# A change to a kernel

A Trainium2 kernel in raw Bass. Each change is traced through the code before it is run; then its result is given, and at the end why.

## The inputs

The reference program's inputs, by name, type and shape:

~~~text
x: float32 [8, 1024, 256]
adj: float32 [8, 1024, 1024]
L0_gnn_W_q: float32 [256, 256]
L0_gnn_b_q: float32 [256]
L0_gnn_W_k: float32 [256, 256]
L0_gnn_b_k: float32 [256]
L0_gnn_W_v: float32 [256, 256]
L0_gnn_b_v: float32 [256]
L0_gnn_w_g: float32 [512]
L0_gnn_b_g: float32 []
L1_gnn_fc_w: float32 [256, 256]
L1_gnn_fc_b: float32 [256]
L1_gnn_q_w: float32 [1, 256]
L1_gnn_q_b: float32 [1]
L1_gnn_k_w: float32 [1, 256]
L1_gnn_k_b: float32 [1]
L2_gnn_Wq: float32 [256, 256]
L2_gnn_bq: float32 [256]
L2_gnn_Wk: float32 [256, 256]
L2_gnn_bk: float32 [256]
L2_gnn_Wv: float32 [256, 256]
L2_gnn_bv: float32 [256]
L2_gnn_Wo: float32 [256, 256]
L2_gnn_bo: float32 [256]
L2_gnn_g1: float32 [256]
L2_gnn_b1: float32 [256]
L2_gnn_g2: float32 [256]
L2_gnn_b2: float32 [256]
L2_gnn_Wf1: float32 [256, 1024]
L2_gnn_bf1: float32 [1024]
L2_gnn_Wf2: float32 [1024, 256]
L2_gnn_bf2: float32 [256]
L3_gnn_Wq: float32 [256, 256]
L3_gnn_bq: float32 [256]
L3_gnn_Wk: float32 [256, 256]
L3_gnn_bk: float32 [256]
L3_gnn_Wv: float32 [256, 256]
L3_gnn_bv: float32 [256]
L3_gnn_Wo: float32 [256, 256]
L3_gnn_bo: float32 [256]
L3_gnn_gamma: float32 [256]
L3_gnn_beta: float32 [256]
~~~

## The kernel

This version passes the check below. Parts that the changes do not touch are left out, as marked.

~~~python
from contextlib import ExitStack
import concourse.bass as bass
from concourse import mybir
P = 128
B, N, D = 8, 1024, 256
H = 8
HD = D // H
F = 4 * D
NT = N // P
DC = D // P
FC = F // P
HG = 4
UNITS = H * NT
GROUPS = UNITS // 8
PAIRS = GROUPS // 2
HALF = 512
LAG = 3
PROBS = 4
SCALE = float(HD) ** -0.5
LN_EPS = 1e-5
# ... lines 21 to 30 left out
STACK = [0, 2, 3]
LAST_STEP = 8 * (GROUPS - 1) + 22
class Ring:
    def __init__(self, banks):
        self.banks, self.index, self.owner, self.nth, self.count = banks, {}, [], [], {"act": 0, "dve": 0, "lo": 0}
        self.lo_done, self.hi_done, self.slots = {}, {}, []
    def add(self, key, owner, split=False):
        self.index[key] = len(self.owner)
        self.owner.append(owner)
        self.count[owner] += 1
        if split:
            self.lo_done[key] = len(self.lo_done) + 1
            if owner == "act":
                self.slots.append(key)
            else:
                self.hi_done[key] = self.count[owner]
        self.nth.append(self.lo_done[key] if owner == "lo" else self.count[owner])
# ... lines 48 to 55 left out
def turn_ring():
    ring = Ring(3)
    def attention(a):
        for s in range(LAST_STEP + 1):
            u = s - LAG
            if 0 <= u < UNITS:
                ring.add((a, "P", u, 0), "act")
                ring.add((a, "P", u, 1), "dve")
            if s >= 20 and (s - 20) % 8 == 0:
                ring.add((a, "O", (s - 20) // 8), "dve")
            if a and s >= 29 and (s - 29) % 16 == 0:
                ring.add((a, "T", (s - 29) // 16), "act")
            if a and s >= 30 and (s - 30) % 16 == 0:
                ring.add((a, "W", (s - 30) // 16), "dve")
    attention(0)
    for t in range(NT):
        ring.add(("gat", t, 0), "act")
        ring.add(("gat", t, 1), "dve")
# ... lines 74 to 86 stand in the diff
def first_ring():
    ring = Ring(4)
    projections(ring, 0)
# ... lines 90 to 109 stand in the diff
    return ring
COLS = {}
_at = 0
for _name, _n in (("bq0", DC), ("bk0", DC), ("bq1", DC), ("bk1", DC), ("bq2", DC), ("bk2", DC), ("g1", DC),
# ... lines 114 to 116 left out
    COLS[_name] = _at
    _at += _n
NCOLS = _at
def graph_layers(nc, t):
    ctx = ExitStack()
    def sb(name, shape, dt=F32):
        return ctx.enter_context(nc.sbuf_tensor(name, shape, dt))
    def sem(name):
        return ctx.enter_context(nc.semaphore(name))
    ident = sb("ident", [P, P])
    vec = sb("vec", [P, NCOLS])
    w_qkv = [sb(f"w_qkv{a}", [P, 3, 2, DC, D], F16) for a in range(3)]
    w_o = [None] + [sb(f"w_o{a}", [P, DC, D]) for a in (1, 2)]
    w_fc = sb("w_fc", [P, 2, DC, D], F16)
    w_up = sb("w_up", [P, 2, DC, F], F16)
    w_down = sb("w_down", [P, 2, FC, D], F16)
    rows = sb("rows", [P, 11, D])
    R_BV, R_BO, R_BF2, R_GAMMA, R_BETA, R_WGA, R_FCB, R_QW = (0, 1, 2), (None, 3, 4), 5, 6, 7, 8, 9, 10
    wide_wg = sb("wide_wg", [P, 2, DC, P], F16)
    wide_kw = sb("wide_kw", [P, DC, P])
    x_sb = sb("x_sb", [P, NT, D])
    ring_adj = sb("ring_adj", [P, 4, N])
# ... lines 139 to 142 left out
    v_sb = sb("v_sb", [P, NT, D])
    col_row = sb("col_row", [P, N])
# ... lines 145 to 150 left out
    xT = flat[:, 0:DC * N].bitcast(F16).rearrange("p (s c n) -> p s c n", s=2, c=DC)
    x_next = ring_adj[:, 0:2, :].rearrange("p s (t d) -> p (s t) d", d=D)
    normed = flat[:, 2048:4096].rearrange("p (t d) -> p t d", t=NT)
    wide_slots = flat[:, 4096:6144].rearrange("p (i n) -> p i n", i=4)
    parts = flat[:, 6144:10240].bitcast(F16).rearrange("p (w s g n) -> p w s g n", w=2, s=2, g=2)
    products = flat[:, 2048:4096].rearrange("p (t d) -> p t d", t=NT)
    featT = flat[:, 10240:12288].rearrange("p (c n) -> p c n", c=DC)
    gat_pt = flat[:, 12288:14336].rearrange("p (b m n) -> p b m n", b=2, m=NT)
    y_sb = flat[:, 14336:16384].rearrange("p (t d) -> p t d", t=NT)
    act_up = flat[:, 8192:16384].bitcast(F16).rearrange("p (s f n) -> p s f n", s=2, f=FC)
# ... lines 161 to 163 left out
    row_add = small[:, 152:160]
    stats = small[:, 160:208].rearrange("p (t s) -> p t s", t=NT)
    mean_var = small[:, 208:224].rearrange("p (t s) -> p t s", t=NT)
    var_eps, rstd = small[:, 224:232], small[:, 232:240]
    low_units = sb("low_units", [P, PROBS])
    bank_sc = ctx.enter_context(nc.psum_tensor("bank_sc", [P, 4, HALF], F32))
    bank_tr = ctx.enter_context(nc.psum_tensor("bank_tr", [P, 3, HALF], F32))
    bank_o = ctx.enter_context(nc.psum_tensor("bank_o", [P, 2 * P], F32))
    def col(name, c=0):
        return vec[:, COLS[name] + c:COLS[name] + c + 1]
# ... lines 174 to 212 left out
        def _(sp):
            for dst, src in loads:
                sp.dma_start(dst, src).then_inc(w_in, 16)
            sp.wait_ge(w_in, 16 * len(loads))
        @block.gpsimd
        def _(pool):
            pool.memset(ident[:, :], 0.0).then_inc(id_zero, 1)
            pool.wait_ge(id_zero, 1)
            pool.affine_select(out=ident[:, :], in_=ident[:, :], compare_op=ALU.not_equal, fill=1.0, base=0,
                               pattern=[[-1, P]], channel_multiplier=1).then_inc(id_ready, 1)
        @block.tensor
        def _(pe):
            pe.wait_ge(id_ready, 1)
            pe.wait_ge(w_in, 16 * len(loads))
            for i in range(len(turned)):
                if i >= 4:
                    pe.wait_ge(w_copied, i - 3)
                for ci in range(DC):
                    for co in range(DC):
                        last = pe.transpose(bank_sc[:, i % 4, (ci * DC + co) * P:(ci * DC + co + 1) * P],
                                            raw[:, i, co, ci * P:(ci + 1) * P], ident[:, :])
                last.then_inc(w_turned, 1)
        @block.scalar
        def _(act):
            act.wait_ge(w_in, 16 * len(loads))
            for _, staged, (hi, _) in straight:
                act.activation(hi, staged, ACT.Copy).then_inc(w_hi, 1)
# ... lines 240 to 268 left out
    turn, dense = turn_ring(), dense_ring()
    parts_out = [sem("q_parts_out"), sem("k_parts_out")]
    x_in, x_res_in = sem("x_in"), sem("x_res_in")
    adj_in = [sem(f"adj_in{i}") for i in range(4)]
    cat_in = [sem(f"cat_in{g}") for g in range(2)]
    y_out = sem("y_out")
# ... lines 275 to 281 stand in the diff
    v_stats, v_normed, v_leaky = sem("v_stats"), sem("v_normed"), sem("v_leaky")
# ... lines 283 to 289 stand in the diff
    late_cat, late_sems = sem("late_cat"), []
    late_sems += [late_cat, x_res_in, y_out]
    X_DONE = [GROUPS, GROUPS + NT, GROUPS + NT + PAIRS, GROUPS + NT + 2 * PAIRS, GROUPS + NT + 3 * PAIRS]
    exps_before = [0, UNITS + NT, 2 * UNITS + NT]
    v_low_before = exps_before
    pvs_before = [0, GROUPS + NT, 2 * GROUPS + NT]
    def unit(u):
        p, g, n, j = u // 16, u // 8 % 2, u // 4 % 2, u % 4
        return p, g, n, HG * g + j, 2 * p + n
    def turned_by(a, group, owner):
# ... lines 300 to 311 stand in the diff
    def x_of(item):
        return t["x"][item].rearrange("o (t p) d -> p (o t) d", p=P)
# ... lines 314 to 320 stand in the diff
                for r, part in enumerate(order):
                    sp.dma_start(cat[32 * r:32 * r + 32, HG * g:HG * g + HG, :],
                                 spill[w, g, part].rearrange("(j d) n -> d j n", j=HG)).then_inc(done[g], 16)
    STACK_DMAS = 8
    def sp_layer0(sp, item, st):
# ... lines 326 to 331 left out
        sp_stack_parts(sp, st.ring, 0, st.stacks, (cat_in[0], late_cat))
    def sp_layer0_end(sp, st):
# ... lines 334 to 366 stand in the diff
            last = pe.matmul(out, lhs(l, c), rhs(r, c), start=(k == 0), stop=(k == len(steps) - 1))
        return last
    def pe_product(pe, ring, key, lhs, rhs, chunks=DC):
        pe_accumulate(pe, pe_bank(pe, ring, key), lhs, rhs, chunks).then_inc(pe_dense, 1)
    def pe_rows_product(pe, ring, key, lhs, rhs, chunks=DC):
        out = pe_bank(pe, ring, key)
# ... lines 373 to 392 stand in the diff
    def act_evacuate(act, ring, key, dst, func=ACT.Copy, **kw):
        act.wait_ge(pe_dense, ring.filled(key))
        act.activation(dst, bank_sc[:, ring.bank(key), :], func, **kw).then_inc(dense_free["act"], 1)
    def act_split(act, ring, key, hi, func=ACT.Copy, **kw):
# ... lines 397 to 403 left out
        act.wait_ge(pe_dense, ring.filled(key))
        act.activation(hi, bank_sc[:, ring.bank(key), :], func, **kw)
        act.activation(wide_slots[:, k % 4, :], bank_sc[:, ring.bank(key), :], func, **kw
                       ).then_inc(dense_free["act"], 1)
# ... lines 408 to 433 stand in the diff
    class Own:
        def __init__(self, dve):
            self.dve, self.n = dve, 0
        def mark(self, ins):
            self.n += 1
            ins.then_inc(v_own, 1)
        def wait(self):
            self.dve.wait_ge(v_own, self.n)
# ... lines 442 to 444 left out
    def dve_split(dve, ring, key, hi, lo):
        if key in ring.hi_done:
            dve.wait_ge(a_hi, ring.hi_done[key])
            whole = bank_sc[:, ring.bank(key), :]
        else:
# ... lines 450 to 466 stand in the diff
        dve.tensor_tensor(v_sb[:, 2 * i:2 * i + 2, :],
# ... lines 468 to 480 stand in the diff
            sp.dma_start(x_next, x_of(slice(0, 1))).then_inc(x_in, 16)
            sp.dma_start(x_sb[:, :, :], x_of(slice(0, 1))).then_inc(x_res_in, 16)
# ... lines 483 to 495 stand in the diff
            act_layer0_start(act, before_loop)
            act_layer0_end(act, before_loop)
        @block.vector
        def _(dve):
            own = Own(dve)
            dve_layer0_start(dve, own, before_loop)
            dve_layer0_end(dve, before_loop)
# ... lines 503 to 507 left out
    with nc.Fori(0, B) as b:
        next_item = bass.ds((b + 1) % B, 1)
        with nc.Block() as block:
# ... lines 511 to 536 left out
            def _(pool):
                def clip(i):
                    tile = ring_adj[:, i % 4, :]
                    pool.wait_ge(adj_in[i % 4], 16 * (i // 4))
                    pool.tensor_scalar(tile, tile, ADJ_MIN, None, ALU.max).then_inc(p_clip, 1)
# ... lines 542 to 548 stand in the diff
                        pool.tensor_scalar(tile, tile, 1.0, -NEG_INF, ALU.subtract, ALU.mult).then_inc(p_bias, 1)
                        return
                    k, gate = i - 2 * NT, col_row[:, :]
# ... lines 552 to 555 left out
                    pool.tensor_scalar(gate, tile, 0.75, 0.25, ALU.mult, ALU.add).then_inc(p_gate, 1)
                    pool.wait_ge(p_gate, 3 * k + 1)
                    pool.tensor_scalar(gate, gate, GATE_MIN, None, ALU.max).then_inc(p_gate, 1)
                    pool.tensor_scalar(tile, tile, 2.0, -1.0, ALU.mult, ALU.add).then_inc(p_gate, 1)
# ... lines 560 to 581 stand in the diff
                    p, g, n, h, tile = unit(u)
                    if a == 0 and u == 8:
# ... lines 584 to 603 left out
                def attention(a, meanwhile=None):
                    for s in range(LAST_STEP + 1):
# ... lines 606 to 640 left out
                        if a and s >= 29 and (s - 29) % 16 == 0:
# ... lines 642 to 646 left out
                            for c in range(DC):
                                for n in range(2):
                                    last = pe.transpose(bank_tr[:, turn.bank(key), (2 * c + n) * P:(2 * c + n + 1) * P],
                                                        o_nat[:, n, c * P:(c + 1) * P], ident[:, :])
                            last.then_inc(pe_turn, 1)
                        if a and s >= 30 and (s - 30) % 16 == 0:
# ... lines 653 to 656 left out
                            for n in range(2):
                                for c in range(DC):
                                    last = pe.matmul(bank_tr[:, turn.bank(key), n * D:(n + 1) * D],
# ... lines 660 to 684 stand in the diff
                        turn_probs(("gat", s), probs[:, s % PROBS, :], s)
                    n = s - 1
                    if n >= 0:
                        for i in range(2):
                            k = turn.index[("gat", n, i)]
                            pe.wait_ge(turn_free[turn.owner[k]], turn.nth[k])
                        if n == 0:
                            pe.wait_ge(dense_free["dve"], dense.nth[dense.index[(1, "feat", 3)]])
                            pe.wait_ge(dense_free["act"], dense.nth[dense.index[(1, "k", 1)]])
                        if n >= 4:
                            pe.wait_ge(v_x, X_DONE[0] + n - 3)
                        for m in range(NT):
# ... lines 697 to 722 stand in the diff
                    tile = ring_adj[:, i % 4, :]
                    if i < NT:
                        if i >= 4:
                            act.wait_ge(adj_in[i % 4], 16 * (i // 4))
# ... lines 727 to 736 left out
                def attention(a, meanwhile=None):
                    first = STACK[a] * NT
                    for s in range(LAST_STEP + 1):
# ... lines 740 to 762 left out
                        if a and s >= 29 and (s - 29) % 16 == 0:
                            pair = (s - 29) // 16
                            if pair >= 1:
# ... lines 766 to 780 stand in the diff
                    if s < NT:
                        if s >= PROBS:
                            act.wait_ge(pe_turn, turn.filled(("gat", s - PROBS, 1)))
                        act.activation(probs[:, s % PROBS, :], col_row[:, :], ACT.Identity,
                                       bias=row_add[:, s:s + 1]).then_inc(a_line, 1)
                    n = s - 1
                    if 0 <= n < NT:
                        act.wait_ge(v_leaky, n + 1)
                        act.activation(probs[:, n % PROBS, :], probs[:, n % PROBS, :], ACT.Exp, scale=-1.0,
                                       bias=low2[:, n:n + 1], accum_out=sums[:, n:n + 1]).then_inc(a_exp, 1)
                    n = s - 2
                    if n >= 0:
# ... lines 793 to 811 stand in the diff
                act_layer0_end(act, in_loop)
            @block.vector
            def _(dve):
                own = Own(dve)
# ... lines 816 to 830 left out
                def finish(a, group):
# ... lines 832 to 839 left out
                    ins = dve.tensor_tensor(
# ... lines 841 to 865 left out
                def attention(a, meanwhile=None):
                    for s in range(LAST_STEP + 1):
                        if s < UNITS:
                            biased(a, s)
                        u = s - LAG
                        if 0 <= u < UNITS:
                            group = u // 8
                            if u % 8 == 0 and group >= 2:
                                dve.wait_ge(pe_pv, pvs_before[a] + group - 1)
# ... lines 875 to 880 stand in the diff
                            finish(a, (s - 20) // 8)
                        if a and s >= 30 and (s - 30) % 16 == 0:
                            project_out(a, (s - 30) // 16)
                def row_stats(tiles):
                    for i in tiles:
                        own.mark(dve.bn_stats(stats[:, i, :], x_sb[:, i, :]))
# ... lines 887 to 919 stand in the diff
                        dve.wait_ge(a_line, s + 1)
                        dve.wait_ge(p_bias, NT + s - 1)
                        dve.tensor_tensor_reduce(buf, buf, ring_adj[:, s % 4, :], -1.0, BIG, ALU.add, ALU.min,
# ... lines 923 to 929 left out
                    if 0 <= n < NT:
                        if n >= 2:
                            dve.wait_ge(pe_pv, GROUPS + n - 1)
                        take_turned(("gat", n, 1), gat_pt[:, n % 2, 4:8, :])
                    n = s - 4
                    if 0 <= n < NT:
                        dve.wait_ge(a_exp, UNITS + n + 1)
                        link(dve.reciprocal(recip[:, n:n + 1], sums[:, n:n + 1]))
                        dve.wait_ge(pe_pv, GROUPS + n + 1)
                        dve.scalar_tensor_tensor(out=x_sb[:, n, :], in0=bank_sc[:, n % 4, 0:D],
                                                 scalar=recip[:, n:n + 1], in1=x_sb[:, n, :], op0=ALU.mult,
                                                 op1=ALU.add).then_inc(v_x, 1)
# ... lines 942 to 960 stand in the diff
                    dve.tensor_tensor(xs, xs, bank_sc[:, dense.bank(("ffn", "down", i)), :].rearrange(
# ... lines 962 to 973 stand in the diff
    nc.sync.wait_ge(x_res_in, 16)
# ... lines 975 to 997 left out
~~~

## The check

Each version is built for the chip and then run in the instruction-level simulator with its race detector on. The run must end, and the outputs must be finite and agree with the reference within bounds. A version can fail by a data race, a semaphore race, a deadlock, NaN or inf, wrong values, a read of memory that it has not written, or a refusal by the build. The simulator fills memory that was never written with NaN and refuses most reads of bytes that still belong to an earlier tile.

## Change 1, to the kernel above

~~~diff
--- before.py
+++ after.py
@@ -74,13 +74,22 @@
     attention(1)
     attention(2)
     return ring
+QK = [(0, 0, 0), (0, 1, 0), (0, 0, 1), (0, 1, 1), (1, 0, 0), (1, 0, 1), (1, 1, 0), (1, 1, 1)]
+UP = [(f, h) for h in range(2) for f in range(FC)]
 def projections(ring, layer):
-    for i in range(4):
-        ring.add((layer, "xT", i), "act" if layer == 2 else "lo", split=True)
+    def x_half(h):
+        for i in (2 * h, 2 * h + 1):
+            ring.add((layer, "xT", i), "act" if layer == 2 else "lo", split=True)
+    x_half(0)
     if layer == 0:
+        x_half(1)
         for i in range(2):
             ring.add((0, "c", i), "act")
+    if layer == 3:
+        ring.add(("ffn", "down", 3), "dve")
     for i in range(8):
+        if layer and i == 2:
+            x_half(1)
         ring.add((layer, "qk", i), "act", split=True)
     for i in range(4):
         ring.add((layer, "v", i), "dve")
@@ -90,20 +99,27 @@
     return ring
 def dense_ring():
     ring = Ring(4)
-    for i in range(4):
-        ring.add((1, "xT", i), "lo", split=True)
-    for i in range(4):
+    for h in range(2):
+        for i in (2 * h, 2 * h + 1):
+            ring.add((1, "xT", i), "lo", split=True)
+        if h == 0:
+            for i in range(2):
+                ring.add((1, "feat", i), "dve")
+        for c in range(DC):
+            ring.add((1, "featT", c, h), "act")
+    ring.add((1, "k", 0), "act")
+    for i in (2, 3):
         ring.add((1, "feat", i), "dve")
-    for i in range(4):
-        ring.add((1, "featT", i), "act")
-    for i in range(2):
-        ring.add((1, "k", i), "act")
+    ring.add((1, "k", 1), "act")
     projections(ring, 2)
-    for i in range(4):
+    for i in (0, 1):
         ring.add(("ffn", "xT", i), "act", split=True)
     for i in range(2 * FC):
+        if i == 4:
+            for x in (2, 3):
+                ring.add(("ffn", "xT", x), "act", split=True)
         ring.add(("ffn", "up", i), "act", split=True)
-    for i in range(4):
+    for i in range(3):
         ring.add(("ffn", "down", i), "dve")
     projections(ring, 3)
     projections(ring, 0)
@@ -275,7 +291,7 @@
     pe_dense, pe_scores, pe_turn, pe_pv = sem("pe_dense"), sem("pe_scores"), sem("pe_turn"), sem("pe_pv")
     dense_free = {"act": sem("dense_free_act"), "dve": sem("dense_free_dve")}
     turn_free = {"act": sem("turn_free_act"), "dve": sem("turn_free_dve")}
-    a_hi = sem("a_hi")
+    a_hi, v_bias = sem("a_hi"), sem("v_bias")
     v_low, v_lo, v_x, v_rowadd, v_own = (sem("v_low"), sem("v_lo"), sem("v_x"),
                                                     sem("v_rowadd"), sem("v_own"))
     dense_free["lo"] = v_lo
@@ -283,7 +299,7 @@
     a_exp, a_ln, a_o, a_line = sem("a_exp"), sem("a_ln"), sem("a_o"), sem("a_line")
     p_gate = sem("p_gate")
     p_clip, p_own, p_bias, p_rstd = sem("p_clip"), sem("p_own"), sem("p_bias"), sem("p_rstd")
-    batch_sems = [p_gate, *parts_out, x_in, *adj_in, *cat_in, pe_dense, pe_scores, pe_turn, pe_pv,
+    batch_sems = [v_bias, p_gate, *parts_out, x_in, *adj_in, *cat_in, pe_dense, pe_scores, pe_turn, pe_pv,
                   dense_free["act"], dense_free["dve"],
                   *turn_free.values(), a_hi, v_low, v_lo, v_x, v_rowadd, v_own, v_stats, v_normed, v_leaky,
                   a_exp, a_ln, a_o, a_line, p_clip, p_own, p_bias, p_rstd]
@@ -300,12 +316,10 @@
         return max(turn.nth[turn.index[(a, "P", u, i)]] for u in range(8 * group, 8 * group + 8) for i in range(2)
                    if turn.owner[turn.index[(a, "P", u, i)]] == owner)
     class Stage:
-        def __init__(self, ring, stacks, rowadd, adj, ln, own, bias):
-            self.ring, self.stacks, self.rowadd = ring, stacks, rowadd
-            self.adj, self.ln, self.own, self.bias = adj, ln, own, bias
-    before_loop = Stage(first_ring(), stacks=0, rowadd=0, adj=0, ln=0, own=0, bias=0)
-    in_loop = Stage(dense, stacks=2, rowadd=1, adj=4 * NT // 4 - 1, ln=3 * NT - 2, own=NT - 2,
-                    bias=3 * NT - 2)
+        def __init__(self, ring, stacks, rowadd, adj, ln):
+            self.ring, self.stacks, self.rowadd, self.adj, self.ln = ring, stacks, rowadd, adj, ln
+    before_loop = Stage(first_ring(), stacks=0, rowadd=0, adj=0, ln=0)
+    in_loop = Stage(dense, stacks=2, rowadd=1, adj=NT - 1, ln=3 * NT - 2)
     def sp_load_adj(sp, item, i):
         sp.dma_start(ring_adj[:, i % 4, :], t["adj"][item, (i % NT) * P:(i % NT + 1) * P, :].rearrange(
             "o p m -> p (o m)")).then_inc(adj_in[i % 4], 16)
@@ -314,7 +328,7 @@
     def sp_stack_parts(sp, ring, layer, stacks, done):
         for g in range(2):
             for w in range(2):
-                sp.wait_ge(v_lo, ring.lo_done[layer, "qk", 4 * g + 2 * w + 1])
+                sp.wait_ge(v_lo, max(ring.lo_done[layer, "qk", i] for i in range(8) if QK[i][0:2] == (g, w)))
                 sp.dma_start(spill[w, g].rearrange("s p n -> p s n"), parts[:, w, :, g, :]).then_inc(parts_out[w], 16)
             for w, (cat, order) in enumerate(((q_cat, (0, 0, 1, 1)), (k_cat, (0, 1, 0, 1)))):
                 sp.wait_ge(parts_out[w], 16 * (2 * stacks + g + 1))
@@ -334,33 +348,25 @@
         for i in range(4):
             sp.wait_ge(adj_in[i], 16 * (st.adj + 1))
         sp.wait_ge(cat_in[0], 16 * STACK_DMAS * (st.stacks + 1))
-    def pool_soul_bias(pool, n, ln, own):
+    def pool_soul_bias(pool, n):
         tile = ring_adj[:, n % 4, :]
-        pool.wait_ge(a_ln, ln)
+        pool.wait_ge(a_ln, n - 1)
         pool.tensor_tensor(tile, tile, col_row[:, :], ALU.add).then_inc(p_own, 1)
-        pool.wait_ge(p_own, own)
+        pool.wait_ge(p_own, n - 1)
         pool.tensor_scalar(tile, tile, row_add[:, n:n + 1], None, ALU.add).then_inc(p_bias, 1)
-    def pool_layer0(pool, st):
-        pool.wait_ge(dense_free["act"], st.ring.nth[st.ring.index[(0, "c", 1)]])
-        pool.wait_ge(v_rowadd, st.rowadd + 1)
-        for n in range(2):
-            pool_soul_bias(pool, n, st.ln + n + 1, st.own + n + 1)
     def pe_bank(pe, ring, key):
         ring.wait_free(pe, key, dense_free)
         return bank_sc[:, ring.bank(key), :]
-    def pe_turn_x(pe, ring, layer, src, ready=None):
-        for i in range(4):
-            if ready is not None:
-                ready(i // 2)
+    def pe_turn_x(pe, ring, layer, src, h):
+        for i in (2 * h, 2 * h + 1):
             out = pe_bank(pe, ring, (layer, "xT", i))
             for q in range(4):
                 last = pe.transpose(out[:, q * P:(q + 1) * P],
                                     src[:, 4 * (i // 2) + q, (i % 2) * P:(i % 2 + 1) * P], ident[:, :])
             last.then_inc(pe_dense, 1)
     TERMS = ((0, 0), (0, 1), (1, 0))
-    def pe_xT_there(pe, ring, layer, halves=(0, 1)):
-        for h in halves:
-            pe.wait_ge(v_lo, ring.lo_done[layer, "xT", 2 * h + 1])
+    def pe_xT_there(pe, ring, layer, h):
+        pe.wait_ge(v_lo, ring.lo_done[layer, "xT", 2 * h + 1])
     def pe_accumulate(pe, out, lhs, rhs, chunks):
         steps = [(c, l, r) for c in range(chunks) for l, r in TERMS]
         for k, (c, l, r) in enumerate(steps):
@@ -373,20 +379,26 @@
         for n in range(2):
             last = pe_accumulate(pe, out[:, n * D:(n + 1) * D], lambda s, c: lhs(n, s, c), rhs, chunks)
         last.then_inc(pe_dense, 1)
-    def pe_project(pe, ring, a):
+    def pe_qk(pe, ring, a, pieces):
         layer, w = STACK[a], w_qkv[a]
-        for i in range(8):
-            g, m, h = i // 4, i // 2 % 2, i % 2
+        for i in pieces:
+            g, m, h = QK[i]
             pe_product(pe, ring, (layer, "qk", i), lambda s, c: w[:, m, s, c, g * P:(g + 1) * P],
                        lambda s, c: xT[:, s, c, h * HALF:(h + 1) * HALF])
+    def pe_v(pe, ring, a):
         for i in range(4):
-            pe_rows_product(pe, ring, (layer, "v", i),
+            pe_rows_product(pe, ring, (STACK[a], "v", i),
                             lambda n, s, c: xT[:, s, c, (2 * i + n) * P:(2 * i + n + 1) * P],
-                            lambda s, c: w[:, 2, s, c, :])
+                            lambda s, c: w_qkv[a][:, 2, s, c, :])
+    def pe_layer0_end(pe, st):
+        pe_qk(pe, st.ring, 0, range(8))
+        pe_v(pe, st.ring, 0)
     def pe_layer0_start(pe, st):
         pe.wait_ge(x_in, 16)
-        pe_turn_x(pe, st.ring, 0, x_next)
-        pe_xT_there(pe, st.ring, 0)
+        for h in range(2):
+            pe_turn_x(pe, st.ring, 0, x_next, h)
+        for h in range(2):
+            pe_xT_there(pe, st.ring, 0, h)
         for i in range(2):
             pe_product(pe, st.ring, (0, "c", i), lambda s, c: wide_wg[:, s, c, :],
                        lambda s, c: xT[:, s, c, i * HALF:(i + 1) * HALF])
@@ -408,26 +420,28 @@
     def xT_half(i, part):
         return xT[:, part, i % 2, (i // 2) * HALF:(i // 2 + 1) * HALF]
     def qk_half(i, part):
-        return parts[:, i // 2 % 2, part, i // 4, (i % 2) * HALF:(i % 2 + 1) * HALF]
-    def act_take_xT(act, ring, layer, gain=None, shift=None):
-        for i in range(4):
+        g, m, h = QK[i]
+        return parts[:, m, part, g, h * HALF:(h + 1) * HALF]
+    def act_take_xT(act, ring, layer, h, gain=None, shift=None):
+        for i in (2 * h, 2 * h + 1):
             if gain is None:
                 act_split(act, ring, (layer, "xT", i), xT_half(i, 0))
             else:
                 act_split(act, ring, (layer, "xT", i), xT_half(i, 0), ACT.Identity, bias=col(shift, i % 2),
                           scale=col(gain, i % 2))
-    def act_take_qk(act, ring, a):
-        for i in range(8):
-            g, m = i // 4, i // 2 % 2
+    def act_take_qk(act, ring, a, pieces):
+        for i in pieces:
+            g, m, _ = QK[i]
             bias = col(f"bk{a}", g) if m else col(f"sbq{a}", g)
             act_split(act, ring, (STACK[a], "qk", i), qk_half(i, 0), ACT.Identity, bias=bias,
                       scale=1.0 if m else SCALE)
     def act_layer0_start(act, st):
-        act_take_xT(act, st.ring, 0)
+        for h in range(2):
+            act_take_xT(act, st.ring, 0, h)
         for i in range(2):
             act_evacuate(act, st.ring, (0, "c", i), col_row[:, i * HALF:(i + 1) * HALF])
     def act_layer0_end(act, st):
-        act_take_qk(act, st.ring, 0)
+        act_take_qk(act, st.ring, 0, range(8))
         for n in range(2):
             act.wait_ge(adj_in[n], 16 * (st.adj + 1))
             act.activation(ring_adj[:, n, :], ring_adj[:, n, :], ACT.Ln, bias=col("log_eps")).then_inc(a_ln, 1)
@@ -450,17 +464,18 @@
             dve.wait_ge(dense_free["act"], ring.nth[ring.index[key]])
             whole = wide_slots[:, ring.slots.index(key) % 4, :]
         dve.tensor_tensor(lo, whole, hi, ALU.subtract).then_inc(v_lo, 1)
-    def dve_split_xT(dve, ring, layer):
-        for i in range(4):
+    def dve_split_xT(dve, ring, layer, h):
+        for i in (2 * h, 2 * h + 1):
             dve_split(dve, ring, (layer, "xT", i), xT_half(i, 0), xT_half(i, 1))
-    def dve_row_sums(dve, own, src, r, add):
-        for n in range(NT):
+    def dve_row_sums(dve, own, src, r, tiles):
+        for n in tiles:
             own.mark(dve.tensor_tensor_reduce(products[:, n, :], src[:, n, :], rows[:, r, :], 1.0, 0.0, ALU.mult,
                                               ALU.add, low[:, n:n + 1]))
+    def dve_row_add(dve, own, add):
         own.wait()
         dve.tensor_scalar(row_add, low, add, None, ALU.add).then_inc(v_rowadd, 1)
-    def dve_split_qk(dve, ring, a):
-        for i in range(8):
+    def dve_split_qk(dve, ring, a, pieces):
+        for i in pieces:
             dve_split(dve, ring, (STACK[a], "qk", i), qk_half(i, 0), qk_half(i, 1))
     def dve_take_rows(dve, ring, key, i, r):
         dve.wait_ge(pe_dense, ring.filled(key))
@@ -468,13 +483,21 @@
                           bank_sc[:, ring.bank(key), :].rearrange("p (n d) -> p n d", n=2),
                           rows[:, r:r + 1, :].to_broadcast([P, 2, D]), ALU.add).then_inc(dense_free["dve"], 1)
     def dve_layer0_start(dve, own, st):
-        dve_split_xT(dve, st.ring, 0)
+        for h in range(2):
+            dve_split_xT(dve, st.ring, 0, h)
         dve.wait_ge(x_in, 16)
-        dve_row_sums(dve, own, x_next, R_WGA, col("bg"))
+        dve_row_sums(dve, own, x_next, R_WGA, range(NT))
+        dve_row_add(dve, own, col("bg"))
     def dve_layer0_end(dve, st):
-        dve_split_qk(dve, st.ring, 0)
+        dve_split_qk(dve, st.ring, 0, range(8))
         for i in range(4):
             dve_take_rows(dve, st.ring, (0, "v", i), i, R_BV[0])
+        for n in range(2):
+            tile = ring_adj[:, n, :]
+            dve.wait_ge(a_ln, st.ln + n + 1)
+            dve.scalar_tensor_tensor(out=tile, in0=tile, scalar=row_add[:, n:n + 1], in1=col_row[:, :], op0=ALU.add,
+                                     op1=ALU.add).then_inc(v_bias, 1)
+        dve.wait_ge(v_bias, 2)
     with nc.Block() as block:
         @block.sync
         def _(sp):
@@ -483,13 +506,10 @@
             sp_layer0(sp, slice(0, 1), before_loop)
             sp_layer0_end(sp, before_loop)
             sp.sem_inc(y_out, 16)
-        @block.gpsimd
-        def _(pool):
-            pool_layer0(pool, before_loop)
         @block.tensor
         def _(pe):
             pe_layer0_start(pe, before_loop)
-            pe_project(pe, before_loop.ring, 0)
+            pe_layer0_end(pe, before_loop)
         @block.scalar
         def _(act):
             act.preload_act_table_set("natural_log_exp_and_others")
@@ -542,7 +562,7 @@
                 def bias(i):
                     tile = ring_adj[:, i % 4, :]
                     if i < NT:
-                        pool_soul_bias(pool, i, i - 1, i - 1)
+                        pool_soul_bias(pool, i)
                         return
                     pool.wait_ge(adj_in[i % 4], 16 * (i // 4))
                     if i < 2 * NT:
@@ -560,22 +580,23 @@
                     pool.wait_ge(p_gate, 3 * k + 3)
                     pool.wait_ge(a_ln, NT - 2 + k + 1)
                     pool.tensor_tensor(tile, tile, gate, ALU.add).then_inc(p_bias, 1)
-                def reciprocal_std(n):
-                    pool.wait_ge(v_stats, n + 1)
-                    pool.tensor_tensor(rstd, var_eps, vec[:, COLS["minus_half"]:COLS["minus_half"] + NT], ALU.pow
-                                       ).then_inc(p_rstd, 1)
+                def reciprocal_std(nth, start, end):
+                    pool.wait_ge(v_stats, nth + 1)
+                    half = vec[:, COLS["minus_half"] + start:COLS["minus_half"] + end]
+                    pool.tensor_tensor(rstd[:, start:end], var_eps[:, start:end], half, ALU.pow).then_inc(p_rstd, 1)
                 for i in range(2, 2 * NT):
                     bias(i)
-                reciprocal_std(0)
+                reciprocal_std(0, 0, 4)
+                reciprocal_std(1, 4, 8)
                 for i in range(2 * NT, 3 * NT):
                     bias(i)
                 clip(3 * NT)
                 clip(3 * NT + 1)
-                reciprocal_std(1)
+                reciprocal_std(2, 0, 4)
+                reciprocal_std(3, 4, 8)
                 for i in range(3 * NT + 2, 4 * NT):
                     clip(i)
-                reciprocal_std(2)
-                pool_layer0(pool, in_loop)
+                reciprocal_std(4, 0, NT)
             @block.tensor
             def _(pe):
                 def scores(a, u):
@@ -660,25 +681,35 @@
                                                      o_T[:, c, n * P:(n + 1) * P], w_o[a][:, c, :],
                                                      start=(c == 0), stop=(c == DC - 1))
                             last.then_inc(pe_turn, 1)
-                attention(0)
-                pe.wait_ge(v_x, X_DONE[0])
-                pe_turn_x(pe, dense, 1, x_sb)
-                pe_xT_there(pe, dense, 1)
-                for i in range(4):
-                    pe_rows_product(pe, dense, (1, "feat", i),
-                                    lambda n, s, c: xT[:, s, c, (2 * i + n) * P:(2 * i + n + 1) * P],
-                                    lambda s, c: w_fc[:, s, c, :])
-                for i in range(4):
-                    c, h = i // 2, i % 2
-                    pe_product(pe, dense, (1, "featT", i), lambda s, k: w_fc[:, s, k, c * P:(c + 1) * P],
-                               lambda s, k: xT[:, s, k, h * HALF:(h + 1) * HALF])
-                pe.wait_ge(dense_free["act"], dense.nth[dense.index[(1, "featT", 3)]])
-                for i in range(2):
-                    out = pe_bank(pe, dense, (1, "k", i))
+                def layer1_turn_x(h):
+                    pe.wait_ge(v_x, GROUPS // 2 * (h + 1))
+                    pe_turn_x(pe, dense, 1, x_sb, h)
+                def features(tile_pairs):
+                    for i in tile_pairs:
+                        pe_rows_product(pe, dense, (1, "feat", i),
+                                        lambda n, s, c: xT[:, s, c, (2 * i + n) * P:(2 * i + n + 1) * P],
+                                        lambda s, c: w_fc[:, s, c, :])
+                def features_turned(h):
                     for c in range(DC):
-                        last = pe.matmul(out, wide_kw[:, c, :], featT[:, c, i * HALF:(i + 1) * HALF], start=(c == 0),
+                        pe_product(pe, dense, (1, "featT", c, h), lambda s, k: w_fc[:, s, k, c * P:(c + 1) * P],
+                                   lambda s, k: xT[:, s, k, h * HALF:(h + 1) * HALF])
+                def k_product(h):
+                    pe.wait_ge(dense_free["act"], dense.nth[dense.index[(1, "featT", 1, h)]])
+                    out = pe_bank(pe, dense, (1, "k", h))
+                    for c in range(DC):
+                        last = pe.matmul(out, wide_kw[:, c, :], featT[:, c, h * HALF:(h + 1) * HALF], start=(c == 0),
                                          stop=(c == DC - 1))
                     last.then_inc(pe_dense, 1)
+                attention(0, lambda: layer1_turn_x(0))
+                pe_xT_there(pe, dense, 1, 0)
+                features((0, 1))
+                features_turned(0)
+                layer1_turn_x(1)
+                pe_xT_there(pe, dense, 1, 1)
+                features_turned(1)
+                k_product(0)
+                features((2, 3))
+                k_product(1)
                 for s in range(NT + 1):
                     if s < NT:
                         pe.wait_ge(a_exp, UNITS + s + 1)
@@ -697,26 +728,46 @@
                             last = pe.matmul(bank_sc[:, n % 4, 0:D], gat_pt[:, n % 2, m, :], v_sb[:, m, :],
                                              start=(m == 0), stop=(m == NT - 1))
                         last.then_inc(pe_pv, 1)
-                pe_turn_x(pe, dense, 2, normed, lambda h: pe.wait_ge(v_normed, 4 * (h + 1)))
-                pe_xT_there(pe, dense, 2)
-                pe_project(pe, dense, 1)
-                attention(1)
-                pe_turn_x(pe, dense, "ffn", normed, lambda h: pe.wait_ge(v_normed, NT + 4 * (h + 1)))
-                pe_xT_there(pe, dense, "ffn")
-                for i in range(2 * FC):
-                    f, h = i // 2, i % 2
+                def turn_normed(n, layer, h):
+                    pe.wait_ge(v_normed, n * NT + 4 * (h + 1))
+                    pe_turn_x(pe, dense, layer, normed, h)
+                def down(pieces):
+                    for i in pieces:
+                        pe_rows_product(pe, dense, ("ffn", "down", i),
+                                        lambda n, s, f: act_up[:, s, f, (2 * i + n) * P:(2 * i + n + 1) * P],
+                                        lambda s, f: w_down[:, s, f, :], FC)
+                turn_normed(0, 2, 0)
+                pe_xT_there(pe, dense, 2, 0)
+                pe_qk(pe, dense, 1, (0, 1))
+                turn_normed(0, 2, 1)
+                pe_xT_there(pe, dense, 2, 1)
+                pe_qk(pe, dense, 1, range(2, 8))
+                pe_v(pe, dense, 1)
+                attention(1, lambda: turn_normed(1, "ffn", 0))
+                pe_xT_there(pe, dense, "ffn", 0)
+                for i, (f, h) in enumerate(UP):
+                    if i == 4:
+                        turn_normed(1, "ffn", 1)
+                    if i == FC:
+                        pe_xT_there(pe, dense, "ffn", 1)
                     pe_product(pe, dense, ("ffn", "up", i), lambda s, c: w_up[:, s, c, f * P:(f + 1) * P],
                                lambda s, c: xT[:, s, c, h * HALF:(h + 1) * HALF])
+                pe.wait_ge(v_lo, dense.lo_done["ffn", "up", FC - 1])
+                down((0, 1))
                 pe.wait_ge(v_lo, dense.lo_done["ffn", "up", 2 * FC - 1])
-                for i in range(4):
-                    pe_rows_product(pe, dense, ("ffn", "down", i),
-                                    lambda n, s, f: act_up[:, s, f, (2 * i + n) * P:(2 * i + n + 1) * P],
-                                    lambda s, f: w_down[:, s, f, :], FC)
-                pe_turn_x(pe, dense, 3, x_sb, lambda h: pe.wait_ge(v_x, X_DONE[2] + 2 * (h + 1)))
-                pe_xT_there(pe, dense, 3)
-                pe_project(pe, dense, 2)
+                down((2,))
+                pe.wait_ge(v_x, X_DONE[2] + 2)
+                pe_turn_x(pe, dense, 3, x_sb, 0)
+                down((3,))
+                pe_xT_there(pe, dense, 3, 0)
+                pe_qk(pe, dense, 2, (0, 1))
+                pe.wait_ge(v_x, X_DONE[2] + 4)
+                pe_turn_x(pe, dense, 3, x_sb, 1)
+                pe_xT_there(pe, dense, 3, 1)
+                pe_qk(pe, dense, 2, range(2, 8))
+                pe_v(pe, dense, 2)
                 attention(2, lambda: pe_layer0_start(pe, in_loop))
-                pe_project(pe, dense, 0)
+                pe_layer0_end(pe, in_loop)
             @block.scalar
             def _(act):
                 def log(i):
@@ -766,15 +817,18 @@
                                 act.wait_ge(pe_turn, turn.filled((a, "W", pair - 1)))
                             take_turned((a, "T", pair), o_T[:, :, :].rearrange("p c n -> p (c n)"))
                 act.preload_act_table_set("natural_log_exp_and_others")
-                attention(0)
-                act_take_xT(act, dense, 1)
-                for i in range(4):
-                    c, h = i // 2, i % 2
-                    act_evacuate(act, dense, (1, "featT", i), featT[:, c, h * HALF:(h + 1) * HALF], ACT.Identity,
-                                 bias=col("fcb", c))
-                for i in range(2):
-                    act_evacuate(act, dense, (1, "k", i), col_row[:, i * HALF:(i + 1) * HALF], ACT.Identity,
+                attention(0, lambda: act_take_xT(act, dense, 1, 0))
+                def take_k(h):
+                    act_evacuate(act, dense, (1, "k", h), col_row[:, h * HALF:(h + 1) * HALF], ACT.Identity,
                                  bias=col("kb"))
+                for h in range(2):
+                    if h:
+                        act_take_xT(act, dense, 1, h)
+                    for c in range(DC):
+                        act_evacuate(act, dense, (1, "featT", c, h), featT[:, c, h * HALF:(h + 1) * HALF],
+                                     ACT.Identity, bias=col("fcb", c))
+                for h in range(2):
+                    take_k(h)
                 act.wait_ge(v_rowadd, 1)
                 act.wait_ge(dense_free["act"], dense.nth[dense.index[(1, "k", 1)]])
                 for s in range(NT + 2):
@@ -793,19 +847,23 @@
                         if n >= 2:
                             act.wait_ge(pe_pv, GROUPS + n - 1)
                         take_turned(("gat", n, 0), gat_pt[:, n % 2, 0:4, :])
-                act_take_xT(act, dense, 2, "g1", "b1")
+                act_take_xT(act, dense, 2, 0, "g1", "b1")
+                act_take_qk(act, dense, 1, (0, 1))
+                act_take_xT(act, dense, 2, 1, "g1", "b1")
                 log(2 * NT)
-                act_take_qk(act, dense, 1)
+                act_take_qk(act, dense, 1, range(2, 8))
                 log(2 * NT + 1)
-                attention(1)
-                act_take_xT(act, dense, "ffn", "g2", "b2")
-                for i in range(2 * FC):
-                    f, h = i // 2, i % 2
+                attention(1, lambda: act_take_xT(act, dense, "ffn", 0, "g2", "b2"))
+                for i, (f, h) in enumerate(UP):
+                    if i == 4:
+                        act_take_xT(act, dense, "ffn", 1, "g2", "b2")
                     act_split(act, dense, ("ffn", "up", i), act_up[:, 0, f, h * HALF:(h + 1) * HALF], ACT.Gelu,
                               bias=col("bf1", f))
                 act.preload_act_table_set("natural_log_exp_and_others")
-                act_take_xT(act, dense, 3)
-                act_take_qk(act, dense, 2)
+                act_take_xT(act, dense, 3, 0)
+                act_take_qk(act, dense, 2, (0, 1))
+                act_take_xT(act, dense, 3, 1)
+                act_take_qk(act, dense, 2, range(2, 8))
                 log(3 * NT)
                 log(3 * NT + 1)
                 attention(2, lambda: act_layer0_start(act, in_loop))
@@ -875,6 +933,11 @@
                             if a == 0 and u == 14:
                                 dve.wait_ge(y_out, 16)
                             take_turned((a, "P", u, 1), pt[:, group % 2, u % 8, 4:8, :])
+                        if a == 1 and s == LAST_STEP - 12:
+                            variance(slice(0, 4))
+                        if a == 1 and s == LAST_STEP - 8:
+                            dve.wait_ge(pe_pv, pvs_before[1] + GROUPS - 1)
+                            normalise(1, 0)
                         if s == LAST_STEP - 4 and meanwhile:
                             meanwhile()
                         if s >= 20 and (s - 20) % 8 == 0:
@@ -887,33 +950,37 @@
                     own.wait()
                     for i in tiles:
                         own.mark(dve.bn_aggr(mean_var[:, i, :], stats[:, i, :]))
-                def norm(n, rest):
-                    row_stats(rest)
+                def variance(tiles):
                     own.wait()
-                    dve.tensor_scalar(var_eps, mean_var[:, :, 1], LN_EPS, None, ALU.add).then_inc(v_stats, 1)
-                    dve.wait_ge(p_rstd, n + 1)
-                    if n == 2:
-                        for i in range(NT):
-                            own.mark(dve.scalar_tensor_tensor(out=y_sb[:, i, :], in0=x_sb[:, i, :],
-                                                              scalar=mean_var[:, i, 0:1], in1=rows[:, R_GAMMA, :],
-                                                              op0=ALU.subtract, op1=ALU.mult))
-                        own.wait()
-                        for i in range(NT):
-                            dve.scalar_tensor_tensor(out=y_sb[:, i, :], in0=y_sb[:, i, :], scalar=rstd[:, i:i + 1],
-                                                     in1=rows[:, R_BETA, :], op0=ALU.mult, op1=ALU.add
-                                                     ).then_inc(v_normed, 1)
-                        return
-                    for i in range(NT):
+                    dve.tensor_scalar(var_eps[:, tiles], mean_var[:, tiles, 1], LN_EPS, None, ALU.add
+                                      ).then_inc(v_stats, 1)
+                def normalise(n, h):
+                    dve.wait_ge(p_rstd, 2 * n + h + 1)
+                    for i in range(4 * h, 4 * h + 4):
                         dve.tensor_scalar(normed[:, i, :], x_sb[:, i, :], mean_var[:, i, 0:1], rstd[:, i:i + 1],
                                           ALU.subtract, ALU.mult).then_inc(v_normed, 1)
-                    dve.wait_ge(v_normed, (n + 1) * NT)
-                attention(0)
-                dve.wait_ge(v_x, X_DONE[0])
-                dve_split_xT(dve, dense, 1)
-                for i in range(4):
-                    dve_take_rows(dve, dense, (1, "feat", i), i, R_FCB)
-                dve.wait_ge(dense_free["dve"], dense.nth[dense.index[(1, "feat", 3)]])
-                dve_row_sums(dve, own, v_sb, R_QW, col("qb"))
+                def output():
+                    row_stats((NT - 2, NT - 1))
+                    variance(slice(0, NT))
+                    dve.wait_ge(p_rstd, 5)
+                    for i in range(NT):
+                        own.mark(dve.scalar_tensor_tensor(out=y_sb[:, i, :], in0=x_sb[:, i, :],
+                                                          scalar=mean_var[:, i, 0:1], in1=rows[:, R_GAMMA, :],
+                                                          op0=ALU.subtract, op1=ALU.mult))
+                    own.wait()
+                    for i in range(NT):
+                        dve.scalar_tensor_tensor(out=y_sb[:, i, :], in0=y_sb[:, i, :], scalar=rstd[:, i:i + 1],
+                                                 in1=rows[:, R_BETA, :], op0=ALU.mult, op1=ALU.add
+                                                 ).then_inc(v_normed, 1)
+                attention(0, lambda: dve_split_xT(dve, dense, 1, 0))
+                for h in range(2):
+                    for i in (2 * h, 2 * h + 1):
+                        dve_take_rows(dve, dense, (1, "feat", i), i, R_FCB)
+                    if h == 0:
+                        dve_split_xT(dve, dense, 1, 1)
+                    dve.wait_ge(dense_free["dve"], dense.nth[dense.index[(1, "feat", 2 * h + 1)]])
+                    dve_row_sums(dve, own, v_sb, R_QW, range(4 * h, 4 * h + 4))
+                dve_row_add(dve, own, col("qb"))
                 for s in range(NT + 5):
                     if s < NT:
                         buf = probs[:, s % PROBS, :]
@@ -942,19 +1009,33 @@
                     if 1 <= n <= NT:
                         dve.wait_ge(v_x, X_DONE[0] + n)
                         row_stats([n - 1])
-                norm(0, [])
-                dve_split_xT(dve, dense, 2)
-                dve_split_qk(dve, dense, 1)
+                    if n == 4:
+                        variance(slice(0, 4))
+                    if n == 6:
+                        normalise(0, 0)
+                variance(slice(4, 8))
+                dve_split_xT(dve, dense, 2, 0)
+                normalise(0, 1)
+                dve_split_qk(dve, dense, 1, (0, 1))
+                dve_split_xT(dve, dense, 2, 1)
+                dve_split_qk(dve, dense, 1, range(2, 8))
                 for i in range(4):
                     dve_take_rows(dve, dense, (2, "v", i), i, R_BV[1])
-                attention(1)
-                norm(1, (NT - 2, NT - 1))
-                dve_split_xT(dve, dense, "ffn")
-                for i in range(2 * FC):
-                    f, h = i // 2, i % 2
+                dve.wait_ge(v_normed, NT)
+                attention(1, lambda: dve_split_xT(dve, dense, "ffn", 0))
+                row_stats((NT - 2, NT - 1))
+                variance(slice(4, 8))
+                for i, (f, h) in enumerate(UP):
+                    if i == 2:
+                        normalise(1, 1)
+                    if i == 4:
+                        dve_split_xT(dve, dense, "ffn", 1)
                     dve_split(dve, dense, ("ffn", "up", i),
                               *(act_up[:, s, f, h * HALF:(h + 1) * HALF] for s in range(2)))
+                dve.wait_ge(v_normed, 2 * NT)
                 for i in range(4):
+                    if i == 3:
+                        dve_split_xT(dve, dense, 3, 0)
                     xs = x_sb[:, 2 * i:2 * i + 2, :]
                     link(dve.tensor_tensor(xs, xs, rows[:, R_BF2:R_BF2 + 1, :].to_broadcast([P, 2, D]), ALU.add))
                     dve.wait_ge(pe_dense, dense.filled(("ffn", "down", i)))
@@ -962,12 +1043,13 @@
                         "p (n d) -> p n d", n=2), ALU.add).then_inc(dense_free["dve"], 1)
                     dve.wait_ge(dense_free["dve"], dense.nth[dense.index[("ffn", "down", i)]])
                     dve.sem_inc(v_x, 1)
-                dve_split_xT(dve, dense, 3)
-                dve_split_qk(dve, dense, 2)
+                dve_split_qk(dve, dense, 2, (0, 1))
+                dve_split_xT(dve, dense, 3, 1)
+                dve_split_qk(dve, dense, 2, range(2, 8))
                 for i in range(4):
                     dve_take_rows(dve, dense, (3, "v", i), i, R_BV[2])
                 attention(2, lambda: dve_layer0_start(dve, own, in_loop))
-                norm(2, (NT - 2, NT - 1))
+                output()
                 dve_layer0_end(dve, in_loop)
         clear_semaphores()
     nc.sync.wait_ge(y_out, 16)
~~~

### Trace

1. The diff, in order.
   - Ring order: `QK` and `UP` tables. `projections` is split into x halves, and `("ffn","down",3)` moves inside layer 3. `dense_ring` interleaves the layer 1 halves (bank_sc, 4 banks).
   - Semaphores: new `v_bias`, added to `batch_sems`. `Stage` loses `own` and `bias`.
   - SP: the `v_lo` wait for spills goes by `QK`.
   - Pool: `pool_layer0` goes. Its first two bias tiles move to DVE in `dve_layer0_end`. `reciprocal_std` works on slices, five calls.
   - PE, ACT, DVE helpers take a half or a list of pieces.
   - DVE: `norm` becomes `variance`, `normalise` and `output`, partly called inside attention 1 and inside the GAT loop.
   - Main streams: first x half of layer 1 and "ffn" moved to `meanwhile`; `turn_normed`, `down`, `features`, `k_product` split by half.

2. Does each stream follow the new ring order? Layer 1 indices are xT0, xT1 = 0, 1; feat0, feat1 = 2, 3; featT(0,0), (1,0) = 4, 5; xT2, xT3 = 6, 7; featT(0,1), (1,1) = 8, 9; k0 = 10; feat2, feat3 = 11, 12; k1 = 13. PE issues turn 0, features (0,1), `features_turned(0)`, turn 1, `features_turned(1)`, `k_product(0)`, features (2,3), `k_product(1)`: equal. ACT takes xT half 0, featT h0, xT half 1, featT h1, k0, k1: equal. DVE splits xT0/1, takes feat0/1, splits xT2/3, takes feat2/3: equal in both "lo" and "dve" counts.

3. Layer 3: the ring has xT0, xT1, down3, qk0, qk1, xT2, xT3, qk2 to qk7, v. PE does `down((2,))`, turn half 0, `down((3,))`, `pe_qk (0,1)`, turn half 1, the rest. DVE splits half 0 at `i == 3`, before taking down 3, and no count is crossed. `X_DONE[2] + 2` means down 0 and 1 are added, hence x_sb tiles 0 to 3, which half 0 turns. No cycle appears.

4. The first halves within attention. `LAST_STEP` = 8*7+22 = 78, so `meanwhile` runs at s = 74. Scores end at s = 63 and `finish` of group 6 is at s = 68. Layer 1 turn half 0 waits `v_x` >= 4, which is groups 0 to 3, tiles 0 to 3. For attention 1, `normalise(1, 0)` runs at s = 70 behind `pe_pv` >= before + 7, so groups 0 to 6 are consumed before normed is written. Which flat columns pt uses is in lines left out; the wait is the one that would cover an even buffer. The "ffn" `variance(slice(0, 4))` at s = 66 feeds `reciprocal_std(2, 0, 4)`, third `v_stats`, third `p_rstd`; `2*1+0+1` = 3. The numbering agrees.

5. Bias tiles moved to DVE: the reads are `row_add`, `col_row` and `ring_adj[:, n, :]`. `a_ln` >= `st.ln + n + 1` orders the log of tile n. ACT wrote col_row before that log on its own stream, and DVE wrote `row_add` earlier, with `v_rowadd`. `dve.wait_ge(v_bias, 2)` completes both before the block ends. `pool_soul_bias` then counts p_own from n = 2: value 1, agreeing with a counter that starts at 0. Closed.

6. The GAT loop on DVE. The statement `n = s - 4` governs the tail. At n, `scalar_tensor_tensor` reads `bank_sc[:, n % 4, 0:D]` and increments `v_x`; then `row_stats([n - 1])`. At n = 4 tiles 0 to 3 have statistics, and `variance(slice(0, 4))` is legal. At n = 6 `normalise(0, 0)` writes normed tiles 0 to 3 and brings `v_normed` to 4. Trips n = 7 and n = 8 still follow. Trip n = 7 reads bank 7 % 4 = 3.

7. What does PE do on `v_normed` = 4? Its own GAT loop ends with n = 7, which waits `v_x` >= `X_DONE[0] + 4` and writes bank 3. Next is `turn_normed(0, 2, 0)`: `pe.wait_ge(v_normed, 0*8 + 4)`, then `pe_turn_x` for (2,"xT",0) and (2,"xT",1). Layer 1 fills indices 0 to 13, so these are indices 14 and 15, banks 2 and 3 in a ring of four. The body of `bank` is left out, but `Ring(4)` and the four-deep reuse make it index modulo 4, and the total is 14+16+24+16+18 = 88.

8. Can `pe_bank` hold PE back? It calls `ring.wait_free(pe, key, dense_free)`, which knows only dense owners. Index 15 follows index 11, (1,"feat",2), owner "dve". PE already waited for feat 3 at GAT n = 0, so this passes at once. `dense_free` contains "act", "dve" and `v_lo`, none of them incremented by the GAT read, which increments `v_x`. No wait for `v_x` >= `X_DONE[0] + 8` stands between.

9. Is bank 2 safe? The n = 6 read of bank 2 precedes `normalise(0, 0)` on DVE, whose queue is strict FIFO by the Trainium skill on PSUM, and PE starts after the fourth normalise. That pair is at least behind a DVE increment placed later. Bank 3 is different: the n = 7 read is issued after those increments. DVE must still pass `a_exp`, the reciprocal with `link`, and `pe_pv`, while PE turns four blocks into bank 2 and then four into bank 3.

10. Was this ordered before? The old PE wait for `v_normed` 4 came from `norm(0, [])`, called after the whole loop and after row statistics had waited `v_x` for `X_DONE[0] + 8`. The early call drops that implied order. The transposes write columns 0:512 of bank 3 while DVE may read columns 0:256. The skill's PSUM page says TensorE writing and VectorE reading one bank and quadrant together is a collision that the hardware does not arbitrate, and that the guard must go by bank.

11. Remaining places: the second half waits `v_normed` 8, after the loop. The "ffn" first half at s = 74 uses bank_sc after all scores were turned (u = 63 at s = 66). Layer 3 turns use dense owners only. Nothing else comes earlier.

12. Forecast: the GAT result of tile 7 in bank 3 and the turned x of layer 2 in bank 3 have no order, on every schedule, already in the first item. The detector should report this before values are compared. No deadlock or build refusal was found ahead of it.

Verdict before the run: it fails with a data race (chance of passing: 5 in 100).

### Result

The version failed with a data race.

~~~text
PsumBankConflict: PSUM bank conflict (core 0): DVE READ(bank_sc) and the earlier PE WRITE(bank_sc) both use PSUM bank 3, partitions 0-31, and nothing orders them: the earlier instruction is PE instruction #1284 and engine DVE is only synchronized with PE instructions through #1276.
Prior Instruction I-2415 :  PE Matmult out=[dt.float32@bank_sc_set+1920:[[2048, 128], [1, 128]]] in=[dt.float32@ident_set:[[128, 128], [1, 128]], dt.float32@pt_set+2944:[[16384, 128], [1, 128]]] start_tensor_calc=True stop_tensor_calc=True is_transpose=True tile_size=(128, 128) tile_position=(0, 0)  update:S[pe_dense]++1
Current Instruction I-7443 : DVE TensorScalarPtr wait:S[pe_pv]>=16 out=[dt.float32@x_sb_set+1792:[[2048, 128], [1, 256]]] in=[dt.float32@bank_sc_set+1536:[[2048, 128], [1, 256]], dt.float32@small_set+151:[[256, 128], [1, 1]], dt.float32@x_sb_set+1792:[[2048, 128], [1, 256]]] op0=AluOpType.mult reverse0=False op1=AluOpType.add reverse1=False apply_transpose=False is_tensor_scalar_addr=False is_scalar_tensor_tensor=True is_tensor_tensor_scan=False negate_second_output=False  update:S[v_x]++1
~~~

## Trying a fix

Steps 8 to 10 found it. PE #1284 (+1920, bank 3) is the last transpose of (2,"xT",1); DVE's read at +1536 with `pe_pv` >= 16 is GAT tile 7. A repair needs `v_x` >= `X_DONE[1]`, 16, before `turn_normed(0, 2, 0)`.

~~~diff
--- before.py
+++ after.py
@@ -737,4 +737,5 @@
                                         lambda n, s, f: act_up[:, s, f, (2 * i + n) * P:(2 * i + n + 1) * P],
                                         lambda s, f: w_down[:, s, f, :], FC)
+                pe.wait_ge(v_x, X_DONE[1])
                 turn_normed(0, 2, 0)
                 pe_xT_there(pe, dense, 2, 0)
~~~

`v_x` reaches 16 only when all eight GAT reads have completed, so both turned banks are free. No cycle forms: DVE's eighth read needs `pe_pv` 16, which PE has already supplied, and later `v_x` increments follow PE's wait. The first half still precedes `normalise(0, 1)`. The risk is a second fault in the reordered attention, FFN or bias code, whose omitted lines cannot be checked; the printed orders appear sound. Chance of passing: 85 in 100.

The patched version passed the check.

The run confirms that the added wait ends the reported conflict, and the check reported no other fault behind it; it was not run on a chip. The patch cures the fault but orders more than that pair needs: (2,"xT",0) in bank 2 also waits for the tile 7 read. It gives up that overlap of turning and the last GAT trip, and keeps the rest of the change. So the try was too strict in saying that a repair needs the wait before `turn_normed(0, 2, 0)`. The tile 6 read of bank 2 already stands before `normalise(0, 0)` on DVE, so the wait could stand inside that turn, between the pieces (2,"xT",0) and (2,"xT",1). That version was not run.

## Why change 1 failed

Order by bank and quadrant decides the case: the rule is in the message and on the Trainium skill's PSUM page. The reported pair touches disjoint columns, but the first two transposes of that piece also overwrite columns 0:256 that DVE still has to read. Formerly `norm(0, [])` came after the loop had waited for `X_DONE[0] + 8`, so `v_normed` carried that order to PE. A chip could raise a collision or take wrong values; not run.

The trace in hindsight. Steps 7 to 10 decided it: indices 14 and 15 in banks 2 and 3, no `v_x` wait, and the n = 7 read issued after `v_normed` reaches 4. Step 7 inferred the body of `bank`, which is left out; the message's offset 1920 settles it for index 15. In step 11, "Nothing else comes earlier" is too broad: `pe_qk(pe, dense, 1, (0, 1))` now starts before the second x half is split, and `down((0, 1))` may start before the second half of the up products is split. The patched version keeps both and passed. Recounted: 78 for `LAST_STEP`, 14 layer 1 entries, 88 in the ring. Step 4 left the columns of `pt` open. The message names `pt_set` with rows of 16384 elements and puts a part of `normed` tile 3 at 2944. With the printed index `pt[:, group % 2, u % 8, 4:8, :]` this fits two buffers of 8192 columns with `normed` in the even one, which the wait of step 4 covers; the line that allocates `pt` is left out. The patched version keeps the same calls in attention 1. The trace named no second fault, and the run of the patched version showed none.

To carry over. When a call that signals another engine is moved up inside a loop over PSUM banks, list the reads of later trips and check that the signalled engine waits, before it writes those banks, for the semaphore those reads raise or for another signal ordered after them, since a ring's own free check may not count them.
